# A change to a kernel

A Trainium2 kernel in raw Bass. Each change is traced through the code before it is run; then its result is given, and at the end why.

## The inputs

The reference program's inputs, by name, type and shape:

~~~text
x: float32 [12500, 256]
src: int32 [200000]
dst: int32 [200000]
edge_attr_96: float32 [200000, 96]
L0_gnn_u: float32 [8, 64]
L0_gnn_W1: float32 [608, 1024]
L0_gnn_b1: float32 [1024]
L0_gnn_W2: float32 [1024, 256]
L0_gnn_b2: float32 [256]
L1_gnn_W1: float32 [256, 256]
L1_gnn_att_src1: float32 [4, 64]
L1_gnn_att_dst1: float32 [4, 64]
L1_gnn_b1: float32 [256]
L1_gnn_W2: float32 [256, 256]
L1_gnn_att_src2: float32 [1, 256]
L1_gnn_att_dst2: float32 [1, 256]
L1_gnn_b2: float32 [256]
~~~

## The kernel

This version passes the check below. Parts that the changes do not touch are left out, as marked.

~~~python
import numpy as np
from contextlib import ExitStack, contextmanager
import concourse.bass as bass
from concourse import mybir
F32 = mybir.dt.float32
BF16 = mybir.dt.bfloat16
I32 = mybir.dt.int32
ALU = mybir.AluOpType
ACT = mybir.ActivationFunctionType
AX = mybir.AxisListType
P = 128
XF = 256
EF = 96
# ... lines 14 to 16 left out
TB = 26
SLOTS = TB + 1
# ... lines 19 to 34 left out
    def sem(name):
        used.append(nc.alloc_semaphore(f"{tag}_{name}"))
        return used[-1]
# ... lines 38 to 43 left out
        self.eng, self.sem, self.n = eng, sem, 0
# ... lines 45 to 48 left out
def structure(nc, s, io, dr, keep):
    NT, NP, NI, KT, NB, ET, EP = s.NT, s.NP, s.NI, s.KT, s.NB, s.ET, s.EP
    JB = 14
    with stage(nc, "structure") as (c, sem):
        sb = lambda n, sh, dt=F32: c.enter_context(nc.sbuf_tensor(n, sh, dt))
# ... lines 54 to 64 left out
        rows = sb("rows", [P, 2, JB, P], I32)
# ... lines 66 to 234 left out
def masks(nc, s, dr, keep):
    NI, KT, NB = s.NI, s.KT, s.NB
    with stage(nc, "masks") as (c, sem):
        sb = lambda n, sh, dt=F32: c.enter_context(nc.sbuf_tensor(n, sh, dt))
        D, Nx, S = keep["D"], keep["Nx"], keep["S"]
# ... lines 240 to 251 left out
        both = sb("both", [1, NI])
# ... lines 253 to 256 left out
        pt = [c.enter_context(nc.psum_tensor(f"pt{i}", [P, 4, P], F32)) for i in range(4)]
# ... lines 258 to 327 left out
        def _(pe):
            pe.wait_ge(ready, 1)
            for n, (q, k0, w) in enumerate(groups):
                if n >= 3:
                    pe.wait_ge(evac, n - 2)
                for k in range(k0, k0 + w):
                    mm = pe.transpose(pt[n % 3][:, k - k0, :], (isl, srcf)[q][:, k, :], keep["ident"][:, :])
# ... lines 335 to 367 left out
        self.n, self.par, self.fills = turn * 2 + i, i % 2, turn + i // 2
# ... lines 369 to 379 left out
    step(Batch(turns, 1, s), after=False)
    step(Batch(turns, 2, s), ahead=False, after=False)
    step(Batch(turns, 3, s), chain=False, ahead=False, after=False)
def attention(nc, s, H, keep, dr, table, acc, adt):
    NT, NI, NB = s.NT, s.NI, s.NB
    W = XF + 2 * H
    HT = H * TB
    D = XF // H
    QT = 8
# ... lines 389 to 394 left out
    with stage(nc, f"attention{H}") as (c, sem):
        sb = lambda n, sh, dt=F32: c.enter_context(nc.sbuf_tensor(f"{n}{H}", sh, dt))
        rows = sb("rows_", [P, 2, TB, W])
# ... lines 398 to 412 left out
        R = sb("R_", [1, H, SLOTS])
# ... lines 414 to 420 left out
        pQ = c.enter_context(nc.psum_tensor(f"pQ{H}", [P, QT, P], F32))
        pA = c.enter_context(nc.psum_tensor(f"pA{H}", [P, 512], F32))
        pS = c.enter_context(nc.psum_tensor(f"pS{H}", [P, 512], F32))
        pG = [c.enter_context(nc.psum_tensor(f"pG{i}{H}", [P, 512], F32)) for i in range(4)]
# ... lines 425 to 452 left out
        def near_at(at, kind, q, ahead=True):
# ... lines 454 to 520 left out
        def _(pe):
            def spans(at, q, ahead):
                pe.wait_ge(near_used, near_at(at, "H", q, ahead))
                for k in CHUNKS[q]:
                    mm = pe.matmul(pQ[:, k - q * QT, :], drow[:, at.par, k, :], keep["nrow"][:, :],
                                   start=True, stop=True, skip_group_check=True)
                mm.then_inc(near_ready, 1)
            def spans_T(at, q, first=False):
# ... lines 529 to 535 left out
                for k in range(ks[0], ks[-1] + 1, 4):
                    w = min(4, ks[-1] + 1 - k)
                    mm = pe.matmul(pQ[:, k - q * QT:k - q * QT + w, :].rearrange("p k e -> p (k e)"), keep["nrow"][:, :],
# ... lines 539 to 541 left out
            def destinations(at, tiles, first=False):
                pe.wait_ge(near_used, NQ if first else near_at(at, "T", NQ - 1) + 1)
                for k in range(TB):
                    mm = pe.matmul(pAD[:, k, :, :].rearrange("p m h -> p (m h)"), onehotT[:, k, :],
# ... lines 546 to 552 left out
            def aggregate(at, ks, ahead=True):
                for k in ks:
# ... lines 555 to 562 left out
                    mm = pe.matmul(pG[(k + 2 * at.par) % 4][:, 0:W], onehot[:, k, :], rows[:, at.par, k, :],
# ... lines 564 to 566 left out
            def step(b, first=False, chain=True, ahead=True, after=True):
# ... lines 568 to 600 left out
                pe.matmul(psF, hot[:, 1, :], keep["ones"][0:1, 0:H], start=False, stop=True,
                          skip_group_check=True).then_inc(cols_ready, 1)
# ... lines 603 to 628 left out
        def _(a):
# ... lines 630 to 644 left out
            def weigh(at, ks):
                for k in ks:
                    for h in range(H):
                        part = rows[:, at.par, k, h * D:(h + 1) * D]
                        ins = a.activation(part, part, ACT.Copy, scale=rows[:, at.par, k, XF + h:XF + h + 1])
# ... lines 650 to 686 left out
        def _(v):
            OPS = 12
            def linked(n):
                def done(ins, k):
                    ins.then_inc(vec, 1)
# ... lines 692 to 697 left out
            def scores(at):
# ... lines 699 to 703 left out
                v.scalar_tensor_tensor(out=z[:, :, :], in0=zv, scalar=0.2, in1=zv,
                                       op0=ALU.mult, op1=ALU.max).then_inc(z_ready, 1)
# ... lines 706 to 714 left out
            def carries(at):
# ... lines 716 to 720 left out
                v.tensor_copy(lrow[:, :, 0:1], R[:, :, TB:SLOTS]).then_inc(vec, 1)
# ... lines 722 to 727 left out
                v.tensor_tensor(cd[:, 0, :, :], R[:, :, 0:TB], recs[:, 2, :, 0:TB], ALU.add).then_inc(vec, 1)
# ... lines 729 to 747 left out
            def weight(at):
                v.wait_ge(w_copied, at.n + 1)
                v.tensor_tensor(rows[:, at.par, :, XF + H:W], pW[:, 1, :, :].rearrange("p h t -> p t h"),
                                keep["last"][:, bass.ds(at.n * TB, TB)].unsqueeze(2).to_broadcast([P, TB, H]),
                                ALU.mult).then_inc(max_copied, 1)
            def weigh(at, q):
                part = rows[:, at.par, 4 * q:4 * q + 4, 0:XF].rearrange("p k (h d) -> p k h d", h=H)
                by = pW[:, 0, :, 4 * q:4 * q + 4].rearrange("p h k -> p k h").unsqueeze(3).to_broadcast([P, 4, H, D])
                v.tensor_tensor(part, part, by, ALU.mult).then_inc(weighed_dve, 1)
            def rescale(at, tile):
# ... lines 758 to 760 left out
                v.tensor_tensor(to, to, scale[:, at.par, :].unsqueeze(2).to_broadcast([P, H, D]),
                                ALU.mult).then_inc(rescaled, 1)
                to = acc[:, bass.ds(tile, 1), XF:XF + H].rearrange("p o h -> p (o h)")
                v.tensor_tensor(to, to, scale[:, at.par, :], ALU.mult).then_inc(rescaled, 1)
                v.wait_ge(rescaled, at.n * 2 + 2)
            def add(at, tile, k):
# ... lines 767 to 771 left out
                v.tensor_tensor(to, to, pG[(k + 2 * at.par) % 4][:, 0:W], ALU.add).then_inc(added, 1)
# ... lines 773 to 805 left out
            v.memset(R[:, :, :], -BIG).then_inc(vec, 1)
# ... lines 807 to 819 left out
        self.par = k % 2
        self.slot = k % per
        self.half = turn + k // per
# ... lines 823 to 834 left out
def edge_chains(nc, s, io, dr, keep):
    EW = s.EP // P
    G = next(g for g in range(16, 0, -1) if EW % g == 0)
    NS = s.NT // 2
    HID = io["w1"].shape[1]
    HC = HID // P
    GF = io["u"].shape[1]
    N2 = 2 * P
    XB = 3
    NG = EW // G
    BUFS = 3
    with stage(nc, "edge_chains") as (c, sem):
        sb = lambda n, sh, dt=F32: c.enter_context(nc.sbuf_tensor(n, sh, dt))
# ... lines 848 to 866 left out
        pE = c.enter_context(nc.psum_tensor("pE", [EF, 4, P], F32))
        pC = c.enter_context(nc.psum_tensor("pC", [P, 2, EF], F32))
# ... lines 869 to 883 left out
        pre = sb("pre", [P, 2, HC, N2])
        pB = c.enter_context(nc.psum_tensor("pB", [P, HC], F32))
        pT = c.enter_context(nc.psum_tensor("pT_pre", [P, 2, N2], F32))
        pH = [c.enter_context(nc.psum_tensor(f"pH{i}", [P, 512], F32)) for i in range(4)]
        x_in = [sem(f"x_pre_in{i}") for i in range(XB)]
        pre_out = [sem("pre_out0"), sem("pre_out1")]
        w_in, bias_ready, bias_added = sem("w1h_in"), sem("bias_sum"), sem("bias_added")
        totals, means, roots = sem("totals"), sem("means"), sem("roots_pre")
        rstds, nbs = sem("rstds"), sem("nbs")
        h_ready, t_ready, t_copied = sem("h_pre_ready"), sem("hT_turned"), sem("hT_copied")
# ... lines 894 to 900 left out
        LAST = (NG - 1) % BUFS
# ... lines 902 to 906 left out
        def _(sp):
            sp.dma_start(nat[:, :], io["dst"].rearrange("(p e) -> p e", p=P)).then_inc(nat_in, 16)
            sp.dma_start(nat_prev[:, :], io["dst_prev"].rearrange("(p e) -> p e", p=P)).then_inc(nat_in, 16)
# ... lines 910 to 915 left out
            sp.dma_start(w1h[:, :, :], io["w1"][0:XF, :].rearrange("(k p) n -> p k n", p=P)).then_inc(w_in, 16)
            sp.dma_start(w1u[:, :], io["w1"][XF + 3 * EF:XF + 3 * EF + GF, :]).then_inc(w_in, 16)
            sp.dma_start(b1[:, :], io["b1"].rearrange("(k p) -> p k", p=P), allow_slow_non_contiguous=True).then_inc(w_in, 16)
            sp.dma_start(u0[:, :], io["u"][0:1, :].rearrange("o f -> f o"), allow_slow_non_contiguous=True).then_inc(w_in, 16)
# ... lines 920 to 937 left out
        def _(a):
# ... lines 939 to 961 left out
            def turned_rows(n):
                a.wait_ge(t_ready, n + 1)
                if n >= 2:
                    a.wait_ge(product, HC * (n - 1))
                a.activation(hT[:, n % 2, :, :], pT[:, :, :], ACT.Copy).then_inc(t_copied, 1)
            def evict(n, ks):
                for k in ks:
                    a.wait_ge(product, HC * n + k + 1)
                    if k == 0 and n >= 2:
                        a.wait_ge(pre_out[n % 2], 16 * (n // 2))
                    a.activation(pre[:, n % 2, k, :], pH[k % 4][:, 0:N2], ACT.Identity, bias=b1[:, k:k + 1]).then_inc(evicted, 1)
# ... lines 973 to 979 left out
            for n in range(NS):
# ... lines 981 to 983 left out
                if n + 1 < NS:
                    normal(n + 1)
                evict(n, range(2, HC - 1))
                if n + 1 < NS:
                    turned_rows(n + 1)
                evict(n, range(HC - 1, HC))
                a.wait_ge(evicted, HC * (n + 1))
                a.dma_start(dr["pre"][n, :, :, :], pre[:, n % 2, :, :]).then_inc(pre_out[n % 2], 16)
            for i in range(2):
                a.wait_ge(pre_out[i], 16 * len(range(i, NS, 2)))
        @block.gpsimd
        def _(g):
# ... lines 996 to 1000 left out
            g.indirect_dma_start(out=fix[:, :, :].rearrange("p m f -> p (m f)"), out_offset=None, in_=dr["rows"],
                                 in_offset=bass.IndirectOffsetOnAxis(ap=head_i[:, 0:1], axis=0)).then_inc(fix_in, 16)
            g.wait_ge(fixed, 2)
            g.indirect_dma_start(out=dr["rows"], out_offset=bass.IndirectOffsetOnAxis(ap=head_i[:, 0:1], axis=0),
# ... lines 1005 to 1007 left out
        def _(pe):
            pe.wait_ge(w_in, 16 * 4)
            for k in range(HC):
                mm = pe.matmul(pB[:, k:k + 1], w1u[:, k * P:(k + 1) * P], u0[:, :], start=True, stop=True,
                               skip_group_check=True)
            mm.then_inc(bias_ready, 1)
            def turn(n):
                pe.wait_ge(h_ready, 2 * n + 2)
                if n >= 1:
                    pe.wait_ge(t_copied, n)
                for t in range(2):
                    for i in range(2):
                        mm = pe.transpose(pT[:, i, t * P:(t + 1) * P], hrow[:, n % 2, t, i * P:(i + 1) * P], keep["ident"][:, :])
                mm.then_inc(t_ready, 1)
            def multiply(n, ks):
                if ks[0] == 0:
                    pe.wait_ge(t_copied, n + 1)
                for k in ks:
                    if HC * n + k >= 4:
                        pe.wait_ge(evicted, HC * n + k - 3)
                    for i in range(2):
                        mm = pe.matmul(pH[k % 4][:, 0:N2], w1h[:, i, k * P:(k + 1) * P], hT[:, n % 2, i, :],
                                       start=(i == 0), stop=(i == 1))
                    mm.then_inc(product, 1)
            turn(0)
            for n in range(NS):
                multiply(n, range(0, HC - 2))
                if n + 1 < NS:
                    turn(n + 1)
                multiply(n, range(HC - 2, HC))
            pe.wait_ge(heads, 2)
            for m in range(2):
                pe.matmul(pE[:, m, :], wide[:, m, :], keep["ident"][:, :], start=True, stop=True, skip_group_check=True)
            pe.wait_ge(chained, 2 * EW)
            for m in range(2):
                mm = pe.transpose(pE[:, 2 + m, :], run[:, LAST, G - 1, m, :], keep["ident"][:, :])
            mm.then_inc(turned, 1)
            pe.wait_ge(carried, 3)
            for m in range(2):
                mm = pe.transpose(pC[:, m, :], carryT[:, m, 0:P], keep["ident"][0:EF, 0:EF])
            mm.then_inc(back, 1)
        @block.vector
        def _(v):
# ... lines 1051 to 1056 left out
            v.tensor_scalar(cut[:, :], same[:, :], -1.0, BIG, ALU.add, ALU.mult).then_inc(masked, 1)
            v.wait_ge(masked, 5)
            def scales(n):
# ... lines 1060 to 1065 left out
                v.tensor_tensor(nb[:, q, :], mean[:, q, :], rstd[:, q, :], ALU.mult).then_inc(nbs, 1)
            for e in range(EW):
# ... lines 1068 to 1071 left out
                if k == G // 2 and g % PAIR == 0 and g // PAIR < NS:
# ... lines 1073 to 1077 left out
                for m, (by, op0, op1) in enumerate(((same, ALU.mult, ALU.add), (cut, ALU.add, ALU.max))):
# ... lines 1079 to 1083 left out
            for n in range(-(-NG // PAIR), NS):
                scales(n)
            v.wait_ge(counted, 2)
            v.scalar_tensor_tensor(out=place[:, 1:EW], in0=same[:, 1:EW], scalar=float(EW), in1=count_i[:, 1:EW],
                                   op0=ALU.mult, op1=ALU.add).then_inc(masked, 1)
# ... lines 1089 to 1098 left out
            v.tensor_tensor(whole[:, 0:1], whole[:, 0:1], same[:, 0:1], ALU.mult).then_inc(masked, 1)
            v.wait_ge(masked, 11)
            v.tensor_scalar(whole[:, 1:2], whole[:, 0:1], -1.0, BIG, ALU.add, ALU.mult).then_inc(masked, 1)
            v.wait_ge(masked, 12)
            for m in range(2):
                v.tensor_copy(wide[:, m, :], whole[:, m:m + 1].to_broadcast([P, EF])).then_inc(masked, 1)
# ... lines 1105 to 1113 left out
            v.tensor_tensor_scan(carryT[:, 0, 1:P + 1], flagT[:, 0, :], endT[:, 0, :], carryT[:, 0, 0:1],
                                 ALU.mult, ALU.add).then_inc(carried, 1)
# ... lines 1116 to 1121 left out
            v.scalar_tensor_tensor(out=fix[:, 0, :], in0=carry[:, 0, :], scalar=same[:, 0:1], in1=fix[:, 0, :],
                                   op0=ALU.mult, op1=ALU.add).then_inc(fixed, 1)
# ... lines 1124 to 1126 left out
def project_attention(v, chain, weights, att, tmp, H):
    for k in range(2):
        for m in range(2):
            chain(v.tensor_tensor(tmp[:, :], weights[:, k, 0:XF], att[:, m, :], ALU.mult))
            chain(v.tensor_reduce(weights[:, k, XF + m * H:XF + (m + 1) * H],
                                  tmp[:, :].rearrange("p (h d) -> p h d", h=H), AX.X, ALU.add))
def node_mlp(nc, s, io, dr, keep):
    NT, NS = s.NT, s.NT // 2
    HID = io["w1"].shape[1]
    HC = HID // P
    H = 4
# ... lines 1138 to 1147 stand in the diff
        att = sb("att", [P, 2, XF])
        tmp = sb("tmp_att", [P, XF])
        has = sb("has", [P, NT])
        inv = sb("inv", [P, NT])
        x = sb("x_rows", [P, 2, 2, XF])
# ... lines 1153 to 1162 stand in the diff
        h1T = sb("h1T", [P, 2, N2])
        grow = sb("g_rows", [P, 2, 2, XF + H])
        st = sb("bn_st", [P, 2, 2, 6])
        mv = sb("bn_mv", [P, 2, 2, 2])
        var = sb("var", [P, 2, 2])
# ... lines 1168 to 1176 stand in the diff
        g_out = [sem("g_out0"), sem("g_out1")]
        w_in, vec, idx_ready = sem("w_in"), sem("vec_c"), sem("idx_ready")
        pre_in = [sem("pre_in0"), sem("pre_in1")]
        hid_ready = sem("hid_ready")
        var_ready = [sem("var_ready0"), sem("var_ready1")]
        root_ready = [sem("root_ready0"), sem("root_ready1")]
        nb_ready = [sem("nb_ready0"), sem("nb_ready1")]
        stats = [sem("stats0"), sem("stats1")]
# ... lines 1185 to 1190 stand in the diff
        passed, passed_pe, passed_v = sem("passed_pool"), sem("passed_pe"), sem("passed_vector")
        block = c.enter_context(nc.Block())
        LOOP = 3
        LOOP_END = LOOP + max(0, (NS - 2 - LOOP) // 2) * 2
        xv = io["x"].rearrange("(s t p) f -> s p t f", p=P, t=2)
        x1v = dr["x1"].rearrange("(s t p) f -> s p t f", p=P, t=2)
        gv = dr["table1"].rearrange("(s t p) f -> s p t f", p=P, t=2)
        tile2 = lambda view, n: view[bass.ds(n, 1), :, :, :].rearrange("o p t f -> (o p) t f")
        def all_steps(eng, step, first=-1):
# ... lines 1200 to 1206 stand in the diff
            for m, name in enumerate(("g1_src", "g1_dst")):
                sp.dma_start(att[:, m, :], io[name].rearrange("h d -> (h d)").unsqueeze(0)
                             .to_broadcast([P, XF])).then_inc(w_in, 16)
            def step(at, n):
                if n is None or n + 2 < NS:
                    if n is None or n >= 0:
                        sp.wait_ge(res_ready, at.n + 1)
                    nxt = at.plus(2)
                    if n is None or n + 2 >= 1:
                        sp.dma_start(x[:, nxt.par, :, :], tile2(xv, nxt.n)).then_inc(x_in[nxt.par], 16)
                        if n is None or n + 2 >= 2:
                            sp.wait_ge(m1_added, at.n * KK + (KK + 2))
                        sp.dma_start(pre[:, nxt.par, :, :], tile2(dr["pre"], nxt.n)).then_inc(pre_in[nxt.par], 16)
                prev = at.plus(-1)
                if n is None or n >= 1:
                    sp.wait_ge(x1_ready, prev.n + 2)
                    sp.dma_start(tile2(x1v, prev.n), x1[:, prev.par, :, :]).then_inc(x1_out[prev.par], 16)
                    sp.wait_ge(go_copied, prev.n * 2 + 3)
                    sp.dma_start(tile2(gv, prev.n), grow[:, prev.par, :, :]).then_inc(g_out[prev.par], 16)
            sp.dma_start(x[:, 0, :, :], tile2(xv, 0)).then_inc(x_in[0], 16)
            sp.dma_start(pre[:, 0, :, :], tile2(dr["pre"], 0)).then_inc(pre_in[0], 16)
            all_steps(sp, step)
            for q in (x1_out, g_out):
                sp.wait_ge(q[0], 16 * ((NS + 1) // 2))
                sp.wait_ge(q[1], 16 * (NS // 2))
        @block.gpsimd
        def _(g):
            def step(at, n):
                if n is not None and n >= NS:
                    return
                if n is None or n >= 2:
                    g.wait_ge(feat_ready, at.n - 1)
                g.tensor_copy(idx[:, at.par, :], keep["end_i"][:, bass.ds(at.n * 2, 2)]).then_inc(idx_ready, 1)
                g.wait_ge(idx_ready, at.n + 1)
                g.sem_inc(passed, 1)
                for t in range(2):
                    g.indirect_dma_start(
                        out=agg[:, at.par, t, :], out_offset=None, in_=dr["rows"],
                        in_offset=bass.IndirectOffsetOnAxis(ap=idx[:, at.par, t:t + 1], axis=0),
                    ).then_inc(agg_in[at.par], 16)
# ... lines 1247 to 1270 stand in the diff
                            mm = pe.transpose(pG[:, i * N2 + t * P:i * N2 + (t + 1) * P], h1[:, t, i * P:(i + 1) * P],
                                              keep["ident"][:, :])
# ... lines 1273 to 1300 stand in the diff
            def hidden(at, kk):
                a.wait_ge(m1_added, at.n * KK + (kk + 3))
                pair = hid[:, at.par, 2 * kk:2 * kk + 2, :]
                a.activation(pair, pair, ACT.Relu).then_inc(hid_ready, 1)
            def roots(at, w):
                a.wait_ge(var_ready[w], at.n + 1)
                a.activation(root[:, w, :], var[:, w, :], ACT.Sqrt).then_inc(root_ready[w], 1)
            def normal(at, w, src, dst, done):
                a.wait_ge(nb_ready[w], at.n + 1)
                for t in range(2):
                    a.activation(dst[:, t, :], src[:, t, :], ACT.Relu, bias=nb[:, w, t:t + 1],
                                 scale=rstd[:, w, t:t + 1]).then_inc(done, 1)
            def step(at, n):
                nxt, prev = at.plus(1), at.plus(-1)
                mlp = n is None or 0 <= n < NS
                if n is None or n >= 1:
                    roots(prev, 1)
                if mlp:
                    hidden(at, 0)
                if n is None or n + 1 < NS:
                    roots(nxt, 0)
                if mlp:
                    hidden(at, 1)
                if n is None or n >= 1:
                    normal(prev, 1, x1[:, prev.par, :, :], h1[:, :, :], h1_ready)
                if mlp:
                    hidden(at, 2)
                if n is None or n + 1 < NS:
                    normal(nxt, 0, x[:, nxt.par, :, :], hrow[:, nxt.par, :, :], h_ready)
                if mlp:
                    hidden(at, 3)
            all_steps(a, step)
# ... lines 1333 to 1339 stand in the diff
            chain(v.tensor_scalar(inv[:, :], keep["cnt"][:, :], 1.0, None, ALU.max))
            chain(v.reciprocal(inv[:, :], inv[:, :]))
            chain(v.tensor_tensor(inv[:, :], inv[:, :], has[:, :], ALU.mult))
            def statistics(at, w, src):
                base = at.n * 5
                for t in range(2):
                    v.bn_stats(st[:, w, t, :], src[:, t, :]).then_inc(stats[w], 1)
                v.wait_ge(stats[w], base + 2)
                v.sem_inc(passed_v, 1)
                for t in range(2):
                    v.bn_aggr(mv[:, w, t, :], st[:, w, t, :]).then_inc(stats[w], 1)
                v.wait_ge(stats[w], base + 4)
                v.tensor_scalar(var[:, w, :].unsqueeze(2), mv[:, w, :, 1:2], LN_EPS, None, ALU.add).then_inc(var_ready[w], 1)
            def inverse(at, w):
# ... lines 1354 to 1356 left out
                v.scalar_tensor_tensor(out=nb[:, w, :].unsqueeze(2), in0=mv[:, w, :, 0:1], scalar=-1.0,
                                       in1=rstd[:, w, :].unsqueeze(2), op0=ALU.mult, op1=ALU.mult).then_inc(nb_ready[w], 1)
            def result(at, n):
                if n is None or n >= 2:
                    v.wait_ge(x1_out[at.par], at.half * 16)
                v.wait_ge(m2_ready, at.n + 1)
                v.tensor_tensor(x1[:, at.par, :, :], res[:, at.par, :, :],
                                pM2[:, :].rearrange("p (t f) -> p t f", t=2), ALU.add).then_inc(x1_ready, 1)
                v.wait_ge(x1_ready, at.n + 2)
                statistics(at, 1, x1[:, at.par, :, :])
            def features(at):
                v.wait_ge(agg_in[at.par], at.half * 32 + 32)
                for t in range(2):
# ... lines 1370 to 1383 stand in the diff
                v.tensor_tensor(res[:, at.par, :, :], x[:, at.par, :, :], hrow[:, at.par, :, :], ALU.add).then_inc(summed, 1)
                v.wait_ge(summed, at.n + 1)
                v.tensor_tensor(res[:, at.par, :, :], res[:, at.par, :, :],
                                b2[:, :].unsqueeze(1).to_broadcast([P, 2, XF]), ALU.add).then_inc(res_ready, 1)
            def step(at, n):
                nxt, prev = at.plus(1), at.plus(-1)
                back = n is None or n >= 1
                front = n is None or n + 1 < NS
                mlp = n is None or 0 <= n < NS
                if back:
                    result(prev, None if n is None else n - 1)
                if mlp:
                    add_first(at, 0)
                if front:
                    v.wait_ge(x_in[nxt.par], nxt.half * 16 + 16)
                    statistics(nxt, 0, x[:, nxt.par, :, :])
                if back:
                    inverse(prev, 1)
                if mlp:
                    add_first(at, 1)
                if front:
                    inverse(nxt, 0)
                    features(nxt)
                if mlp:
                    add_first(at, 2)
                    add_first(at, 3)
                if back:
                    v.wait_ge(gt_ready, prev.n + 1)
# ... lines 1412 to 1429 stand in the diff
            v.sem_inc(x1_ready, 1)
            v.sem_inc(gt_copied, 1)
            v.sem_inc(go_copied, 1)
            v.sem_inc(m1_added, 2)
            all_steps(v, step)
def open_layer(nc, s, H, keep, adt):
    NT = s.NT
    with stage(nc, f"open_layer{H}") as (c, sem):
        rest = c.enter_context(nc.sbuf_tensor(f"rest{H}", [P, NT, H], F32))
        vec = sem("vec_o")
        block = c.enter_context(nc.Block())
        @block.vector
        def _(v):
# ... lines 1443 to 1445 left out
            chain(v.tensor_tensor(rest[:, :, :], ald, adt[:, :, 0, :], ALU.subtract))
            chain(v.tensor_copy(adt[:, :, 1, :], rest[:, :, :]))
            chain(v.tensor_tensor(rest[:, :, :], rest[:, :, :], adt[:, :, 1, :], ALU.subtract))
            chain(v.tensor_copy(adt[:, :, 2, :], rest[:, :, :]))
def close_layer(nc, s, H, io, dr, keep, acc, last):
    NT = s.NT
    D = XF // H
    WG = XF + 2
    BUFS = 4
    table = dr["table2"] if last else dr["table1"]
    bias_in = io["g2_b"] if last else io["g1_b"]
    with stage(nc, f"close_layer{H}") as (c, sem):
        sb = lambda n, sh, dt=F32: c.enter_context(nc.sbuf_tensor(f"{n}_cl{H}", sh, dt))
        pb = lambda n: c.enter_context(nc.psum_tensor(f"{n}_cl{H}", [P, 512], F32))
# ... lines 1460 to 1477 left out
        grow = sb("grow", [P, BUFS, XF + 1])
        zero = sb("zero", [P, XF + 8])
        wg = sb("wg", [P, 2, WG])
        att = sb("att", [P, 2, XF])
        pT = [pb("pT0"), pb("pT1")]
        pO = [pb("pO0"), pb("pO1")]
        own_in = [sem(f"own_in{i}") for i in range(BUFS)]
        out_done = [sem(f"out_done{i}") for i in range(BUFS)]
        w_in, vec, e_ready, e_done, own_ready = sem("w_in_l"), sem("vec_l"), sem("e_ready"), sem("e_done"), sem("own_ready")
        y_steps, y_ready, elu_ready, cleared, h2_ready = sem("y_steps"), sem("y_ready"), sem("elu_ready"), sem("cleared"), sem("h2_ready")
        own_scaled, mn_ready = sem("own_scaled"), sem("mn_ready")
        t_ready, t_copied, o_ready, o_copied = sem("t_ready_l"), sem("t_copied_l"), sem("o_ready"), sem("o_copied")
        block = c.enter_context(nc.Block())
# ... lines 1491 to 1494 left out
        ov = (io["out"] if last else dr["table2"]).rearrange("(j p) f -> j p f", p=P)
        END = NT if last else NT + 2
        at_tile = lambda view, n: view[bass.ds(n, 1), :, :].rearrange("o p f -> (o p) f")
        @block.sync
        def _(sp):
            sp.dma_start(bias[:, :], bias_in.unsqueeze(0).to_broadcast([P, XF])).then_inc(w_in, 16)
            if not last:
                sp.dma_start(wg[:, :, 0:XF], io["g2_w"].rearrange("(k p) n -> p k n", p=P)).then_inc(w_in, 16)
                for q, name in enumerate(("g2_src", "g2_dst")):
                    sp.dma_start(att[:, q, :], io[name].rearrange("h d -> (h d)").unsqueeze(0)
                                 .to_broadcast([P, XF])).then_inc(w_in, 16)
# ... lines 1506 to 1509 left out
            def step(at, n):
                if last or n is None or n < NT:
                    sp.wait_ge(y_ready, at.n + 1)
                if n is None or n + BUFS < NT:
# ... lines 1514 to 1516 left out
                elif n is None or n >= 2:
                    prev = at.plus(-2)
                    sp.wait_ge(o_copied, prev.n + 1)
                    sp.dma_start(at_tile(ov, prev.n), grow[:, prev.slot, :]).then_inc(out_done[prev.slot], 16)
# ... lines 1521 to 1526 left out
        def _(g):
            def step(at, n):
                if n is not None and n >= NT:
                    return
                loads = 32 if last else 16
                g.wait_ge(own_in[at.slot], at.half * loads + loads)
                if n is None or n >= 2:
                    g.wait_ge(y_ready, at.n - 1)
                g.tensor_tensor(own[:, at.par, :].rearrange("p (h d) -> p h d", h=H),
                                hrow[:, at.slot, :].rearrange("p (h d) -> p h d", h=H),
                                gb[:, bass.ds(at.n, 1), :].rearrange("p o h -> p (o h)").unsqueeze(2)
                                .to_broadcast([P, H, D]), ALU.mult).then_inc(own_scaled, 1)
# ... lines 1539 to 1541 left out
            g.wait_ge(w_in, 16 if last else 64)
# ... lines 1543 to 1545 left out
        def _(pe):
            def step(at, n):
                if n is not None and not 1 <= n <= NT:
# ... lines 1549 to 1551 left out
                for i in range(2):
                    mm = pe.transpose(pT[prev.par][:, i * P:(i + 1) * P], h2[:, prev.par, i * P:(i + 1) * P],
                                      keep["ident"][:, :])
                mm.then_inc(t_ready, 1)
                pe.wait_ge(t_copied, prev.n + 1)
                if n is None or n >= 3:
                    pe.wait_ge(o_copied, prev.n - 1)
                for i in range(2):
                    mm = pe.matmul(pO[prev.par][:, 0:WG], h2T[:, prev.par, i, :], wg[:, i, :], start=(i == 0), stop=(i == 1))
                mm.then_inc(o_ready, 1)
# ... lines 1562 to 1565 left out
        def _(a):
# ... lines 1567 to 1569 left out
            def step(at, n):
                if n is None or n < NT:
# ... lines 1572 to 1574 left out
                    a.activation(acc[:, bass.ds(at.n, 1), :].rearrange("p o w -> p (o w)"), zero[:, :],
                                 ACT.Copy).then_inc(cleared, 1)
                if n is None or n >= 2:
                    prev = at.plus(-2)
                    a.wait_ge(o_ready, prev.n + 1)
                    if n is None or n - 2 >= BUFS:
                        a.wait_ge(out_done[prev.slot], prev.half * 16)
                    for name, col in (("als", XF), ("ald", XF + 1)):
                        a.activation(keep[name][:, bass.ds(prev.n, 1), 0:1].rearrange("p o h -> p (o h)"),
                                     pO[prev.par][:, col:col + 1], ACT.Copy)
                    a.activation(grow[:, prev.slot, :], pO[prev.par][:, 0:XF + 1], ACT.Copy).then_inc(o_copied, 1)
                if n is None or 1 <= n <= NT:
                    prev = at.plus(-1)
                    a.wait_ge(t_ready, prev.n + 1)
                    a.activation(h2T[:, prev.par, :, :].rearrange("p i n -> p (i n)"), pT[prev.par][:, 0:2 * P],
                                 ACT.Copy).then_inc(t_copied, 1)
# ... lines 1591 to 1595 left out
        def _(v):
# ... lines 1597 to 1599 left out
            v.wait_ge(w_in, 16 if last else 64)
# ... lines 1601 to 1620 left out
            def output(at, n):
                def done(ins):
                    ins.then_inc(y_steps, 1)
                    v.wait_ge(y_steps, at.n + 1)
                heads = lambda ap: ap.rearrange("p (h d) -> p h d", h=H)
                if last and (n is None or n >= BUFS):
                    v.wait_ge(out_done[at.slot], at.half * 16)
                sums = acc[:, bass.ds(at.n, 1), 0:XF].rearrange("p o f -> p (o f)")
                part = ga[:, bass.ds(at.n, 1), :].rearrange("p o h -> p (o h)")
                if last:
                    v.wait_ge(own_in[at.slot], at.half * 32 + 32)
# ... lines 1632 to 1652 left out
def setup(nc, s, keep):
    with stage(nc, "setup") as (c, sem):
        diag = c.enter_context(nc.sbuf_tensor("diag", [P, P], I32))
        cols = c.enter_context(nc.sbuf_tensor("cols", [P, P], I32))
# ... lines 1657 to 1659 left out
        def _(g):
            g.iota(diag[:, :], pattern=[[1, P]], base=0, channel_multiplier=-1).then_inc(filled, 1)
            g.iota(cols[:, :], pattern=[[1, P]], base=0, channel_multiplier=0).then_inc(filled, 1)
# ... lines 1663 to 1665 left out
        def _(v):
            v.wait_ge(filled, 3)
            v.tensor_scalar(keep["ident"][:, :], diag[:, :], 0.0, None, ALU.is_equal).then_inc(filled, 1)
            v.tensor_copy(keep["iota"][:, :], cols[:, :]).then_inc(filled, 1)
# ... lines 1670 to 1682 left out
def gnn_layer_then_gat(nc, s, io):
    H1, H2 = io["g1_src"].shape[0], io["g2_src"].shape[0]
    dram = lambda n, sh, dt=F32: nc.dram_tensor(n, sh, dt).ap()
    dr = dict(tab=dram("tab_d", [s.NI, TABW]), drow=dram("drow_d", [5, s.NI, P], BF16), src=dram("src_d", [P, s.NL], I32), jrow=dram("jrow_d", [1, s.NL], I32), ends=dram("ends_d", [3, s.NI]),
              rows=dram("rows_d", [s.EP, 2 * EF]), pre=dram("pre_d", [s.NT // 2, P, io["w1"].shape[1] // P, 2 * P]), x1=dram("x1_d", [s.NP, XF]),
              table1=dram("table1_d", [s.NP, XF + H1]), table2=dram("table2_d", [s.NP, XF + H2]))
    with ExitStack() as c:
        sb = lambda n, sh, dt=F32: c.enter_context(nc.sbuf_tensor(n, sh, dt))
        keep = dict(ident=sb("k_ident", [P, P]), iota=sb("k_iota", [P, P], BF16), ones=sb("k_ones", [P, 16]),
# ... lines 1692 to 1695 left out
                    items_in=c.enter_context(nc.semaphore("items_in")))
# ... lines 1697 to 1708 left out
        for layer, H in ((1, H1), (2, H2)):
# ... lines 1710 to 1717 left out
def kernel(**inputs):
# ... lines 1719 to 1734 left out
    io = {n: nc.dram_tensor(f"in_{n}", a.shape, mybir.dt.from_np(a.dtype), kind="ExternalInput").ap()
          for n, a in arrays.items()}
    io["out"] = nc.dram_tensor("out_x", (s.NP, XF), F32, kind="ExternalOutput").ap()
# ... lines 1738 to 1740 left out
~~~

## The check

Each version is built for the chip and then run in the instruction-level simulator with its race detector on. The run must end, and the outputs must be finite and agree with the reference within bounds. A version can fail by a data race, a semaphore race, a deadlock, NaN or inf, wrong values, a read of memory that it has not written, or a refusal by the build. The simulator fills memory that was never written with NaN and refuses most reads of bytes that still belong to an earlier tile. The race detector takes semaphore waits and drains, with what follows from them, as order. Queue order serves between TensorE's matmuls and transposes, except in the row-tile case below; on another engine it does not order a compute instruction's write after an earlier compute instruction's read, whatever the distance. It also counts as data races, when nothing orders them, two engines on one PSUM bank and 32-partition quadrant, reads included; two matmuls from different row tiles of one tiling mode into one bank and quadrant; and two Pool instructions in which different Q7 cores both read or both write the same 16 partitions, the cores being counted from each operand's start partition. A wait on an engine's compute instruction covers its earlier compute instructions. Most reads of SBUF or PSUM bytes last written under another tensor's name are refused, padding included.

## Change 1, to the kernel above

~~~diff
--- before.py
+++ after.py
@@ -1138,10 +1138,12 @@
     WG = XF + 2 * H
     N2 = 2 * P
     KK = HC // 2
+    R = 3 * EF - 2 * P
     with stage(nc, "node_mlp") as (c, sem):
         sb = lambda n, sh, dt=F32: c.enter_context(nc.sbuf_tensor(n, sh, dt))
         pb = lambda n: c.enter_context(nc.psum_tensor(n, [P, 512], F32))
-        w1e = sb("w1e", [EF, 3, HID])
+        w1e = sb("w1e", [P, 2, HID])
+        w1r = sb("w1r", [P, HC // 4, P])
         w2 = sb("w2", [P, HC, XF])
         b2 = sb("b2", [P, XF])
         wg = sb("wg", [P, 2, WG])
@@ -1153,10 +1155,10 @@
         agg = sb("agg_rows", [P, 2, 2, 2 * EF])
         idx = sb("idx_agg", [P, 2, 2], I32)
         hrow = sb("h_rows", [P, 2, 2, XF])
-        feat = sb("feat", [P, 2, 2, 3 * EF])
+        feat = sb("feat", [P, 2, 2, 3 * P])
         res = sb("res", [P, 2, 2, XF])
         pre = sb("pre_in", [P, 2, HC, N2])
-        fT = sb("fT", [EF, 2, 3, N2])
+        fT = sb("fT", [P, 2, 3, N2])
         hid = sb("hid", [P, 2, HC, N2])
         x1 = sb("x1_rows", [P, 2, 2, XF])
         h1 = sb("h1_rows", [P, 2, XF])
@@ -1168,9 +1170,9 @@
         root = sb("root", [P, 2, 2])
         rstd = sb("rstd", [P, 2, 2])
         nb = sb("nb", [P, 2, 2])
-        pF0, pF1, pM2, pG = pb("pF0"), pb("pF1"), pb("pM2"), pb("pG_")
-        pGo = [pb("pGo0"), pb("pGo1")]
-        pM1 = [pb("pM1a"), pb("pM1b")]
+        pF0, pM2, pG, pGo = pb("pF0"), pb("pM2"), pb("pG_"), pb("pGo")
+        pF1 = pG
+        pM1 = [pb(f"pM1{i}") for i in range(4)]
         x_in = [sem("x_in0"), sem("x_in1")]
         agg_in = [sem("agg_in0"), sem("agg_in1")]
         x1_out = [sem("x1_out0"), sem("x1_out1")]
@@ -1185,6 +1187,7 @@
         summed = sem("summed_c")
         h_ready, h1_ready, feat_ready, res_ready = sem("h_ready"), sem("h1_ready"), sem("feat_ready"), sem("res_ready")
         t_ready, t_copied, m1_ready, m1_added = sem("t_ready"), sem("t_copied"), sem("m1_ready"), sem("m1_added")
+        rest_ready = sem("rest_ready")
         projected = sem("projected")
         m2_ready, x1_ready, gt_ready, gt_copied = sem("m2_ready"), sem("x1_ready"), sem("gt_ready"), sem("gt_copied")
         go_ready, go_copied = sem("go_ready"), sem("go_copied")
@@ -1200,7 +1203,10 @@
             steps(eng, first, LOOP, LOOP_END, NS + 1, step)
         @block.sync
         def _(sp):
-            sp.dma_start(w1e[:, :, :], io["w1"][XF:XF + 3 * EF, :].rearrange("(k p) n -> p k n", p=EF)).then_inc(w_in, 16)
+            sp.dma_start(w1e[:, :, :], io["w1"][XF:XF + 2 * P, :].rearrange("(k p) n -> p k n", p=P)).then_inc(w_in, 16)
+            rest = io["w1"][XF + 2 * P:XF + 3 * EF, :].rearrange("r (g q n) -> g r q n", g=4, n=P)
+            for g in range(4):
+                sp.dma_start(w1r[g * R:(g + 1) * R, :, :], rest[g]).then_inc(w_in, 16)
             sp.dma_start(w2[:, :, :], io["w2"].rearrange("(k p) n -> p k n", p=P)).then_inc(w_in, 16)
             sp.dma_start(b2[:, :], io["b2"].unsqueeze(0).to_broadcast([P, XF])).then_inc(w_in, 16)
             sp.dma_start(wg[:, :, 0:XF], io["g1_w"].rearrange("(k p) n -> p k n", p=P)).then_inc(w_in, 16)
@@ -1247,24 +1253,28 @@
             all_steps(g, step, first=0)
         @block.tensor
         def _(pe):
-            pe.wait_ge(w_in, 16 * 6)
+            pe.wait_ge(w_in, 16 * 10)
             pe.wait_ge(projected, 1)
             def step(at, n):
                 nxt, prev = at.plus(1), at.plus(-1)
                 mlp = n is None or 0 <= n < NS
                 if mlp:
                     pe.wait_ge(t_copied, at.n + 2)
+                    pe.wait_ge(m1_added, at.n * KK + 2)
+                    for h in range(2):
+                        for kk in range(KK):
+                            rows = slice(kk * R, (kk + 1) * R)
+                            pe.matmul(pM1[kk][:, h * N2:(h + 1) * N2], w1r[rows, h, :], fT[rows, at.par, 2, :],
+                                      start=(h == 0), stop=False, skip_group_check=True)
                     for kk in range(KK):
-                        pe.wait_ge(m1_added, at.n * KK + (kk + 1))
                         for h in range(2):
                             cols = slice((2 * kk + h) * P, (2 * kk + h + 1) * P)
-                            for i in range(3):
-                                mm = pe.matmul(pM1[kk % 2][:, h * N2:(h + 1) * N2], w1e[:, i, cols], fT[:, at.par, i, :],
-                                               start=(i == 0), stop=(i == 2), skip_group_check=True)
+                            for i in range(2):
+                                mm = pe.matmul(pM1[kk][:, h * N2:(h + 1) * N2], w1e[:, i, cols], fT[:, at.par, i, :],
+                                               start=False, stop=(i == 1), skip_group_check=True)
                         mm.then_inc(m1_ready, 1)
                 if n is None or n >= 1:
                     pe.wait_ge(h1_ready, prev.n * 2 + 2)
-                    pe.wait_ge(gt_copied, prev.n + 1)
                     pe.sem_inc(passed_pe, 1)
                     for t in range(2):
                         for i in range(2):
@@ -1273,28 +1283,33 @@
                     mm.then_inc(gt_ready, 1)
                 if n is None or n + 1 < NS:
                     pe.wait_ge(feat_ready, nxt.n + 1)
-                    pe.wait_ge(t_copied, nxt.n + 1)
                     pe.sem_inc(passed_pe, 1)
                     for t in range(2):
-                        for i in range(3):
-                            out = (pF0, pF0, pF1)[i][0:EF, (i % 2) * N2 + t * P:(i % 2) * N2 + (t + 1) * P]
-                            mm = pe.transpose(out, feat[:, nxt.par, t, i * EF:(i + 1) * EF], keep["ident"][:, :])
+                        for i in range(2):
+                            mm = pe.transpose(pF0[:, i * N2 + t * P:i * N2 + (t + 1) * P],
+                                              feat[:, nxt.par, t, i * P:(i + 1) * P], keep["ident"][:, :])
                     mm.then_inc(t_ready, 1)
                 if n is None or n >= 1:
                     pe.wait_ge(gt_copied, prev.n + 2)
-                    pe.wait_ge(go_copied, prev.n * 2 + 1)
+                if n is None or n + 1 < NS:
                     for t in range(2):
-                        for i in range(2):
-                            mm = pe.matmul(pGo[t][:, 0:WG], h1T[:, i, t * P:(t + 1) * P], wg[:, i, :], start=(i == 0), stop=(i == 1))
-                        mm.then_inc(go_ready, 1)
+                        mm = pe.transpose(pF1[:, t * P:(t + 1) * P], feat[:, nxt.par, t, 2 * P:3 * P], keep["ident"][:, :])
+                    mm.then_inc(rest_ready, 1)
                 if mlp:
                     pe.wait_ge(hid_ready, at.n * KK + KK)
                     pe.wait_ge(x1_ready, at.n + 1)
-                    for t in range(2):
+                for t in range(2):
+                    if n is None or n >= 1:
+                        pe.wait_ge(go_copied, prev.n * 2 + (t + 1))
+                        for i in range(2):
+                            mm = pe.matmul(pGo[:, 0:WG], h1T[:, i, t * P:(t + 1) * P], wg[:, i, :], start=(i == 0), stop=(i == 1))
+                        mm.then_inc(go_ready, 1)
+                    if mlp:
                         for k in range(HC):
                             mm = pe.matmul(pM2[:, t * XF:(t + 1) * XF], hid[:, at.par, k, t * P:(t + 1) * P], w2[:, k, :],
                                            start=(k == 0), stop=(k == HC - 1), skip_group_check=True)
-                    mm.then_inc(m2_ready, 1)
+                        if t:
+                            mm.then_inc(m2_ready, 1)
             all_steps(pe, step)
         @block.scalar
         def _(a):
@@ -1333,7 +1348,7 @@
         @block.vector
         def _(v):
             chain = Chain(v, vec)
-            v.wait_ge(w_in, 16 * 6)
+            v.wait_ge(w_in, 16 * 10)
             project_attention(v, chain, wg, att, tmp, H)
             v.sem_inc(projected, 1)
             chain(v.tensor_scalar(has[:, :], keep["cnt"][:, :], 1.0, None, ALU.min))
@@ -1370,14 +1385,17 @@
                     j = at.n * 2 + t
                     v.tensor_scalar(feat[:, at.par, t, 0:2 * EF], agg[:, at.par, t, :],
                                     has[:, bass.ds(j, 1)], None, ALU.mult)
-                    ins = v.tensor_scalar(feat[:, at.par, t, 2 * EF:3 * EF], agg[:, at.par, t, 0:EF],
+                    v.tensor_scalar(feat[:, at.par, t, 2 * EF:2 * P], agg[:, at.par, t, 0:EF - R],
+                                    inv[:, bass.ds(j, 1)], None, ALU.mult)
+                    ins = v.tensor_scalar(feat[:, at.par, t, 2 * P:3 * P].rearrange("p (g r) -> p g r", g=4),
+                                          agg[:, at.par, t, EF - R:EF].unsqueeze(1).to_broadcast([P, 4, R]),
                                           inv[:, bass.ds(j, 1)], None, ALU.mult)
                 ins.then_inc(feat_ready, 1)
             def add_first(at, kk):
                 if kk == 0:
                     v.wait_ge(pre_in[at.par], at.half * 16 + 16)
                 v.wait_ge(m1_ready, at.n * KK + (kk + 1))
-                v.tensor_tensor(hid[:, at.par, 2 * kk:2 * kk + 2, :].rearrange("p k n -> p (k n)"), pM1[kk % 2][:, :],
+                v.tensor_tensor(hid[:, at.par, 2 * kk:2 * kk + 2, :].rearrange("p k n -> p (k n)"), pM1[kk][:, :],
                                 pre[:, at.par, 2 * kk:2 * kk + 2, :].rearrange("p k n -> p (k n)"), ALU.add).then_inc(m1_added, 1)
             def residual(at):
                 v.wait_ge(h_ready, at.n * 2 + 2)
@@ -1412,18 +1430,19 @@
                     v.tensor_copy(h1T[:, :, :].rearrange("p i n -> p (i n)"), pG[:, :]).then_inc(gt_copied, 1)
                 if front:
                     v.wait_ge(t_ready, nxt.n + 1)
-                    v.tensor_copy(fT[:, nxt.par, 0:2, :].rearrange("p i n -> p (i n)"), pF0[0:EF, :])
-                    v.tensor_copy(fT[:, nxt.par, 2, :], pF1[0:EF, 0:N2]).then_inc(t_copied, 1)
+                    v.tensor_copy(fT[:, nxt.par, 0:2, :].rearrange("p i n -> p (i n)"), pF0[:, :])
+                    v.wait_ge(rest_ready, nxt.n + 1)
+                    v.tensor_copy(fT[:, nxt.par, 2, :], pF1[:, 0:N2]).then_inc(t_copied, 1)
                 if back:
                     for t in range(2):
                         v.wait_ge(go_ready, prev.n * 2 + (t + 1))
                         if t == 0 and (n is None or n >= 3):
                             v.wait_ge(g_out[prev.par], prev.half * 16)
                         v.tensor_copy(keep["ald"][:, bass.ds(prev.n * 2 + t, 1), :].rearrange("p o h -> p (o h)"),
-                                      pGo[t][:, XF + H:WG])
+                                      pGo[:, XF + H:WG])
                         v.tensor_copy(keep["als"][:, bass.ds(prev.n * 2 + t, 1), :].rearrange("p o h -> p (o h)"),
-                                      pGo[t][:, XF:XF + H])
-                        v.tensor_copy(grow[:, prev.par, t, :], pGo[t][:, 0:XF + H]).then_inc(go_copied, 1)
+                                      pGo[:, XF:XF + H])
+                        v.tensor_copy(grow[:, prev.par, t, :], pGo[:, 0:XF + H]).then_inc(go_copied, 1)
                 if front:
                     residual(nxt)
             v.sem_inc(t_copied, 1)
~~~

### Trace

1. Diff inventory, in order.
- `R = 3 * EF - 2 * P` is 288 - 256 = 32.
- `w1e` goes from [96,3,HID] to [128,2,HID]. New `w1r` is [128, HC//4, 128].
- `feat` rows go from 288 to 384 columns. `fT` goes from 96 to 128 partitions.
- PSUM: `pF0, pM2, pG, pGo` plus four `pM1`; `pF1 = pG`.
- New semaphore `rest_ready`.
- Sync: one `w1e` load and four `w1r` loads. `w_in` waits become 160 on PE and vector.
- PE: row-tiled K=32 matmuls, then two K=128 matmuls per half. The waits on `gt_copied` (prev.n+1), `t_copied` (nxt.n+1) and the per-kk `m1_added` go. `pF1` transposes move after the `gt_copied` wait. `pGo` matmuls interleave with `pM2`.
- Vector: three feature ops per t, `pM1[kk]`, a `rest_ready` wait, single `pGo`.

2. Sizes. `hidden(at, 0..3)` and KK = HC//2 give KK=4, HC=8, HID=1024. Per partition, `w1e` drops from 12288 to 8192 bytes, `w1r` adds 1024, and `feat` grows from 4608 to 6144. The total falls by 1536 bytes. PSUM holds 4+4 = 8 banks, and held 8 before. Both fit.

3. Weight layout. `w1e` takes w1 rows XF..XF+255, and `rest` takes the next 32. With "r (g q n) -> g r q n", g=4, n=128, q is 2. Column g*256+q*128+n lands in `w1r[g*32+r, q, n]`. PE uses `w1r[rows, h, :]` with rows = kk*32..kk*32+31, which are columns (2kk+h)*128 onward, the same as `cols`. Each destination has shape [32,2,128]. The four loads cover all 128 partitions.

4. `w_in` count: w1e 1, w1r 4, w2 1, b2 1, wg 1, att 2 makes 10 loads, or 160. Both waits say `16 * 10`, the full total, so no partial count can satisfy them.

5. Feature layout. The old third block was `agg[0:96]*inv`. Now columns 192:256 take agg 0:64, and 256:384 take four copies of agg 64:96. All 384 columns are written, and the [P,4,32] shapes match. After the transpose, partition g*32+r of `fT[:, par, 2, :]` holds feature 256+r, matching `w1r`. The value is the same contraction over 288 rows. `feat_ready` sits on the last vector op, which covers the earlier ones.

6. Are the K=32 matmuls legal? Operands start at partitions 0/32/64/96, both alike, with 128 output columns. The Trainium skill (TensorE: Matmul & The Clock Gate) allows exactly those starts. Moving N=256 fp32 is half a bank.

7. Do different row tiles share a bank? Tile kk writes only `pM1[kk]`, for h=0 and h=1, so each bank sees one 32-row tile. The K=128 matmuls that follow are in the full-array mode, not another row tile of the 32-row mode. The checked conflict needs one mode, so queue order carries the accumulation.

8. Written bits. In bank kk, h=0 has start=True: it clears the bank over four quadrants, then writes columns 0:256. h=1 has start=False on clear bits, so it overwrites 256:512. The K=128 matmuls all have start=False and add on both halves. The Trainium skill's PSUM page gives this as the idiom for two groups in one bank with disjoint columns. Nothing issues another start in that bank before `m1_ready`.

9. Reuse of `pM1`. The single wait is `m1_added >= 4n+2`. Vector starts it at 2 and adds 4 per tile. At n=0 it is 2; at n=1 it is 6, all four reads of tile 0; at n=NS-1 it is 4(NS-1)+2. This covers every bank before the first K=32 matmul. `add_first` waits on `m1_ready` 4n+kk+1, and each kk increments on its own last matmul. PE works in bank kk+1 while vector reads bank kk.

10. Removed `t_copied >= nxt.n+1` before `pF0`. At step n >= 0 the mlp part already waited `at.n + 2`, the same number. At n=-1 the old value was 1, the initial `sem_inc`, and there is no earlier tenant. At n=NS no feature transpose runs. No order is lost.

11. `pF1` aliasing `pG`. Step -1 writes tile 0's remainder, and vector's copy takes `t_copied` to 2. Step 0 waits for 2, then writes tile 1. Step 1 waits for `t_copied` 3 before the h1 transposes overwrite it. They raise `gt_ready`; vector copies, and `gt_copied` becomes 2. PE waits for prev.n+2 = 2, then writes tile 2's remainder. Step 2 waits for `t_copied` 4. For the last step n=NS, step NS-1 waited for `t_copied` NS+1, which includes tile NS-1. The removed `gt_copied >= prev.n+1` was met by the previous step's wait for prev.n+2, or by the initial 1 when prev.n=0. A vector read of this bank never overlaps a PE write.

12. `rest_ready` reaches nxt.n+1 once per front step on PE, and vector waits for that number before reading `pF1`. `t_copied` follows both `fT` copies. Could `fT` be overwritten while read? Tile n+1 reuses tile n-1's parity, whose matmuls precede the `t_ready` seen. `feat` of that parity was transposed at step n-2, and vector has waited for its `rest_ready`.

13. Single `pGo`. `go_copied` starts at 1. For prev.n=0, t=0 waits for 1 and t=1 waits for 2, which is the copy of t=0. For prev.n=1, t=0 waits for 3, both earlier copies. The increment is on the third vector read, covering the two before it. `pM2` t=0 runs between them in another bank.

14. Is there a cycle now that `pGo` follows `hid_ready`? Vector does all four `add_first` and `inverse(nxt, 0)` before its `gt_ready` wait. ACT then finishes `hidden(at, 3)` without needing `pGo`. PE gets `gt_copied`, issues the remainder, gets `hid_ready` and `x1_ready`, and issues t=0. Vector has `rest_ready`, reads `go_ready` 2*prev+1 and copies. PE proceeds to t=1 and `m2_ready`, which vector needs only next step. At n=NS the mlp parts drop out on all engines. No cycle.

15. `h1T` is rewritten only after vector saw both `go_ready` counts of the earlier step. `pM2` is rewritten after `x1_ready >= at.n+1`, whose increment is on the read of the previous tile. `hid` reuse follows `m2_ready` in `result`. The `h1` overwrite follows vector's earlier `gt_ready`, through `nb_ready`.

16. Forecast. No fault follows from the printed lines. The riskiest new access is the mixed K=32 and K=128 accumulation in `pM1[kk]`, closed by `start=(h == 0)` with one row tile per bank and by `pe.wait_ge(m1_added, at.n * KK + 2)`. Next is `pF1 = pG`, closed by the `gt_copied` prev.n+2 and `t_copied` at.n+2 waits. The version should pass. The remaining doubt is builder treatment of fp32 row tiles.

Verdict before the run: it passes the check (chance of passing: 84 in 100).

### Result

The version passed the check. It also gave the right result on a Trainium2 chip.

## Why change 1 passed

A near version failed with a data race:

~~~text
PsumBankConflict: PSUM bank conflict (core 0): DVE READ(pM1) and the earlier PE WRITE(pM1) both use PSUM bank 4, partitions 0-31, and nothing orders them: the earlier instruction is PE instruction #1072 and engine DVE is only synchronized with PE instructions through #1062.
Prior Instruction I-11914 :  PE Matmult out=[dt.float32@pM1_set+256:[[2048, 128], [1, 256]]] in=[dt.float32@fT_set+256:[[1536, 128], [1, 256]], dt.float32@w1e_set+1536:[[2048, 128], [1, 128]]] start_tensor_calc=False stop_tensor_calc=True tile_size=(128, 128) tile_position=(0, 0) 
[cut]
~~~

From that version to this one (the hunks that bear on the fault; 2 others are left out):

~~~diff
--- before.py
+++ after.py
@@ -1261,22 +1261,19 @@
                 if mlp:
                     pe.wait_ge(t_copied, at.n + 2)
-                    for q in range(HC // 4):
-                        if n != 0 or q:
-                            pe.wait_ge(m1_added, at.n * KK + 2 * q)
-                        half = slice(q * N2, (q + 1) * N2)
-                        for g in range(4):
-                            rows = slice(g * R, (g + 1) * R)
-                            pe.matmul(pM1[:, g, half], w1r[rows, q, :], fT[rows, at.par, 2, :],
-                                      start=True, stop=False, skip_group_check=True)
-                        for g in range(4):
-                            k = 4 * q + g
+                    pe.wait_ge(m1_added, at.n * KK + 2)
+                    for h in range(2):
+                        for kk in range(KK):
+                            rows = slice(kk * R, (kk + 1) * R)
+                            pe.matmul(pM1[kk][:, h * N2:(h + 1) * N2], w1r[rows, h, :], fT[rows, at.par, 2, :],
+                                      start=(h == 0), stop=False, skip_group_check=True)
+                    for kk in range(KK):
+                        for h in range(2):
+                            cols = slice((2 * kk + h) * P, (2 * kk + h + 1) * P)
                             for i in range(2):
-                                mm = pe.matmul(pM1[:, g, half], w1e[:, i, k * P:(k + 1) * P], fT[:, at.par, i, :],
+                                mm = pe.matmul(pM1[kk][:, h * N2:(h + 1) * N2], w1e[:, i, cols], fT[:, at.par, i, :],
                                                start=False, stop=(i == 1), skip_group_check=True)
-                            if g % 2:
-                                mm.then_inc(m1_ready, 1)
+                        mm.then_inc(m1_ready, 1)
                 if n is None or n >= 1:
                     pe.wait_ge(h1_ready, prev.n * 2 + 2)
-                    pe.wait_ge(t_copied, at.n + 2)
                     pe.sem_inc(passed_pe, 1)
                     for t in range(2):
@@ -1399,7 +1396,6 @@
                     v.wait_ge(pre_in[at.par], at.half * 16 + 16)
                 v.wait_ge(m1_ready, at.n * KK + (kk + 1))
-                b0, half = 2 * (kk % 2), kk // 2 * N2
-                v.tensor_tensor(hid[:, at.par, 2 * kk:2 * kk + 2, :], pM1[:, b0:b0 + 2, half:half + N2],
-                                pre[:, at.par, 2 * kk:2 * kk + 2, :], ALU.add).then_inc(m1_added, 1)
+                v.tensor_tensor(hid[:, at.par, 2 * kk:2 * kk + 2, :].rearrange("p k n -> p (k n)"), pM1[kk][:, :],
+                                pre[:, at.par, 2 * kk:2 * kk + 2, :].rearrange("p k n -> p (k n)"), ALU.add).then_inc(m1_added, 1)
             def residual(at):
                 v.wait_ge(h_ready, at.n * 2 + 2)
~~~

The riskiest place is a PE write into a `pM1` bank while vector still reads it. Here tile output kk owns bank kk. All K=32 matmuls follow `pe.wait_ge(m1_added, at.n * KK + 2)`, which counts all four reads of the previous tile. Each `m1_ready` follows the last write of its own bank, so later matmuls go to other banks.

The near version gave the four banks four outputs per half. `add_first` kk=0 read half 0 of the first two banks. The q=1 round wrote half 1 of those same banks after waiting only for `at.n * KK + 2 * q`, or 4n+2. Since `v.sem_inc(m1_added, 2)` starts the count, that value holds before any read of the current tile.

The message fits: `pM1_set+256` is bank g=0, half 1, and `w1e_set+1536` is i=1, k=4. From #1062 (likely k=1, i=1) come four matmuls for k=2 and 3, four K=32 ones and two for k=4: #1072. The reader is likely kk=0; its operand is cut.

The deciding rule is in the check and the PSUM skill page: two engines on one bank and quadrant collide, even at disjoint columns. The bit order is kept by `start=(h == 0)` and one row tile per bank.

The trace in hindsight. The forecast was right. Step 9 decided it: the wait gives 2 at n=0 and 6 at n=1, all reads of the previous tile, and each bank is finished before its `m1_ready`. Steps 7 and 8 close the row-tile and written-bit risks, and steps 11 and 13 the shared `pG` and the single `pGo`. The recounts hold: 12288 - 8192 bytes saved, 1024 and 1536 added, net 1536 less; ten loads, 160. Step 16 left open the builder's treatment of fp32 row tiles; the build and simulator accepted them, and the chip run gave the right result.

To carry over. When several matmul outputs are packed into halves of PSUM banks and the reader of the first half is signalled before the second half is written, check by bank that the wait before the second half's writes counts the current tile's reads of the first half, with the semaphore's starting value included.
